# A change to a kernel

A Trainium2 kernel in raw Bass. Each change is traced through the code before it is run; then its result is given, and at the end why.

## The inputs

The reference program's inputs, by name, type and shape:

~~~text
x: float32 [3125, 128]
src: int32 [53125]
dst: int32 [53125]
edge_weight: float32 [53125]
L0_gnn_Wl: float32 [4, 128, 128]
L0_gnn_bl: float32 [4, 128]
L0_gnn_Wr: float32 [4, 128, 128]
L0_gnn_ln_w: float32 [4, 128]
L0_gnn_ln_b: float32 [4, 128]
L1_gnn_W: float32 [128, 128]
L1_gnn_b: float32 [128]
L2_gnn_Wq: float32 [128, 128]
L2_gnn_Wk: float32 [128, 128]
L2_gnn_Wv: float32 [128, 128]
L2_gnn_Wo: float32 [128, 128]
L2_gnn_bo: float32 [128]
L2_gnn_bn1_g: float32 [128]
L2_gnn_bn1_b: float32 [128]
L2_gnn_bn2_g: float32 [128]
L2_gnn_bn2_b: float32 [128]
L2_gnn_W1: float32 [128, 256]
L2_gnn_b1: float32 [256]
L2_gnn_W2: float32 [256, 128]
L2_gnn_b2: float32 [128]
L3_gnn_W: float32 [128, 128]
L3_gnn_b: float32 [128]
~~~

## The kernel

This version passes the check below. Parts that the changes do not touch are left out, as marked.

~~~python
import numpy as np
import concourse.bass as bass
from concourse import mybir
from contextlib import ExitStack, contextmanager
fp32, fp16, bf16, i32 = mybir.dt.float32, mybir.dt.float16, mybir.dt.bfloat16, mybir.dt.int32
ALU = mybir.AluOpType
ACT = mybir.ActivationFunctionType
AX = mybir.AxisListType
N, E, C = 3125, 53125, 128
HEADS, HD = 8, 16
TILE = 125
NT = N // TILE
LANES = 128
CH = -(-E // LANES)
CHP = CH + 24
ROWS, ROWG = 104, CH // 104
NO_NODE = 4000.0
BWN = 25
BW = N // BWN
BKEYS = BWN * NT
SA = 13
BHALF = SA * BWN
BK = 5
AK = 2
DS = 5
DW = 4 * BWN
CHUNK_OFF = 60000
BLK = 500
NBLK = N // BLK
EPS = 1e-5
GRP = 4
NG = CH // GRP
VW = C + HEADS
def tile_edge(t, side):
    p = t / NT
    return E * p + side * 5.0 * (E * p * (1.0 - p)) ** 0.5
def group_tiles(g):
    first, last = g * GRP * LANES, (g + 1) * GRP * LANES
    lo = min([t for t in range(NT) if tile_edge(t + 1, 1) > first] + [NT - 1])
    hi = max(t for t in range(NT) if tile_edge(t, -1) < last)
    return list(range(lo, hi + 1))
GTILES = [group_tiles(g) for g in range(NG)]
assert max(len(ts) for ts in GTILES) <= 2
# ... lines 44 to 49 stand in the diff
class Steps:
    def __init__(self, eng, sem):
        self.eng, self.sem, self.n, self.base = eng, sem, 0, 0
    def done(self, ins):
        ins.then_inc(self.sem, 1)
        self.n += 1
    def wait(self):
        self.eng.wait_ge(self.sem, self.base + self.n)
    def run(self, ins):
        self.done(ins)
        self.wait()
    @contextmanager
    def loop(self, count, per):
        n0, base0 = self.n, self.base
        with self.eng.Fori(0, count) as i:
            self.base = base0 + i * per
            yield i
            assert self.n - n0 == per, (self.n - n0, per)
        self.base = base0
        self.n = n0 + per * count
def load_registers(nc, engine, row, hi, in_range=None):
    _, vals = nc.values_load_multi_w_load_instructions(row, engines=[engine], min_val=0, max_val=hi,
                                                       skip_runtime_bounds_check_because=in_range)
    return vals
def build(nc, x, src, dst, Wl, bl, Wr, ln_w, ln_b, W1g, b1g, Wq, Wk, Wv, Wo, bo, bn1_g, bn1_b,
          bn2_g, bn2_b, W1, b1, W2, b2, W3g, b3g, out):
    ET = mybir.EngineType
    V, S, G, T = nc.vector, nc.scalar, nc.gpsimd, nc.tensor
    dram = lambda name, shape, dt: nc.dram_tensor(name, shape, dt, kind="Internal").ap()
    deg_d = dram("deg_d", (N,), fp32)
    build_table_d = dram("build_table_d", (BW, 4), i32)
    key_d = dram("key_d", (LANES, CHP), fp32)
    sl_d = dram("sl_d", (LANES, CHP), fp32)
    wt_d = dram("wt_d", (C, 10, C), fp32)
    srcidx_d = dram("srcidx_d", (LANES, CHP), i32)
    dstf_d = dram("dstf_d", (LANES, CHP), fp32)
    reldst_d = dram("reldst_d", (LANES, CHP), fp32)
    win_table_d = dram("win_table_d", (1, 128), i32)
    kv_d = dram("kv_d", (N, 2 * C), fp32)
    q_d = dram("q_d", (N, C), fp32)
    counts_d = dram("counts_d", (TILE, (NT - SPILL) * N), fp16)
    ctx = ExitStack()
    with ctx:
        def sb(name, shape, dt, scope=ctx):
            return scope.enter_context(nc.sbuf_tensor(name, shape, dt))
        def sem(name):
            return ctx.enter_context(nc.semaphore(name))
        ps = [ctx.enter_context(nc.psum_tensor(f"bank{i}", [128, 512], fp32)) for i in range(8)]
        ident = sb("ident", [128, 128], fp32)
        alpha = sb("alpha", [128, 8], fp32)
        inv_alpha = sb("inv_alpha", [128, 8], fp32)
        ident_a = sb("ident_a", [128, 5, TILE], bf16)
        eps_t = sb("eps_t", [128, 1], fp32)
# ... lines 103 to 108 left out
        with s1:
# ... lines 110 to 166 left out
            with nc.Block() as block:
                @block.sync
                def _(sp):
                    for rows, arr in ((dst_rows, dst), (src_rows, src)):
                        n3 = (ROWG - 1) * ROWS * LANES
                        sp.dma_start(rows[:, 0:ROWG - 1, :],
# ... lines 173 to 175 left out
                        sp.dma_start(rows[0:full, ROWG - 1, :],
                                     arr[n3:n3 + full * LANES].rearrange("(r p) -> r p", p=LANES)).then_inc(edges_in, 16)
                        rest = E - n3 - full * LANES
                        sp.dma_start(rows[full:full + 1, ROWG - 1, 0:rest],
# ... lines 180 to 308 left out
                def _(pe):
# ... lines 310 to 316 left out
                    for p, rows in ((4, dst_rf), (5, src_rf)):
                        for g in range(ROWG):
                            last = T.transpose(ps[p][:, g * ROWS:(g + 1) * ROWS], rows[:, g, :], ident[0:ROWS, 0:ROWS])
# ... lines 320 to 329 left out
        counts_all = sb("counts_all", [128, NT * N + 3], fp16)
        counts = counts_all[0:TILE, 0:NT * N].rearrange("p (s d) -> p s d", s=NT)
        s2 = ExitStack()
        with s2:
# ... lines 334 to 352 left out
            def late_columns(row, shape, dt=fp32):
                n = int(np.prod(shape))
                at0 = row * N + N - 1125 + (row * N + N - 1125) % 2
                view = counts_all[:, at0:at0 + 2 * n].bitcast(dt)
# ... lines 357 to 398 left out
            with nc.Block() as block:
# ... lines 400 to 427 left out
                def _(dve):
# ... lines 429 to 464 left out
                    def keys(j, w, r, first):
# ... lines 466 to 473 left out
                        if r == 3 and not isinstance(j, int):
                            add_degrees(j - 1, DW)
                    with dve.If(total <= BW):
                        over_windows(dve, ET.DVE, keys)
                        add_degrees(BW // 4 - 1, DW)
                        add_degrees(BW // 4, N - BW // 4 * DW)
                    with dve.Else():
# ... lines 481 to 496 left out
                        add_degrees(BW // 4, N - BW // 4 * DW)
                @block.tensor
                def _(pe):
# ... lines 500 to 509 left out
                    def count(j, w, r, _first):
# ... lines 511 to 514 left out
                        for k in range(BK):
                            pe.wait_ge(pair_ready, w * BK + k + 2)
                            for o, cols in ((a, slice(0, BHALF)), (b, slice(BHALF, BKEYS))):
# ... lines 518 to 520 left out
                        if r == 1 and not isinstance(j, int):
# ... lines 522 to 538 left out
                    with pe.If(total <= BW):
# ... lines 540 to 542 left out
                        degrees(BW // 4, N - BW // 4 * DW)
                    with pe.Else():
# ... lines 545 to 552 left out
                        degrees(BW // 4, N - BW // 4 * DW)
                @block.scalar
                def _(act):
# ... lines 556 to 576 left out
                    def step(j, w, r, first):
                        if not (isinstance(w, int) and w == BW - 1):
# ... lines 579 to 583 left out
                        prepare(0, 0, first[0])
                        over_windows(act, ET.Activation, step, ahead=1)
                    with act.Else():
                        act.wait_ge(windows_out, 32)
                        with act.Fori(0, BW // 2) as j:
                            evacuate(j * 2, 0)
                            evacuate(j * 2 + 1, 1)
                        evacuate(BW - 1, 0)
        PER = {
            "sage": dict(agg_done=1, agg_scaled=1, xt_done=1, xt_copied=1, y_done=1, y_free=1, stats_ready=1,
                         std_ready=1, z_ready=1, relu_ready=1, parts_ready=1, ln_step=3, x0_in=0, out_done=0),
            "sage_res": dict(agg_done=1, agg_scaled=1, xt_done=1, xt_copied=1, y_done=1, y_free=1, stats_ready=2,
                             std_ready=2, z_ready=2, relu_ready=2, parts_ready=1, ln_step=6, x0_in=16, out_done=0),
            "message": dict(agg_done=1, agg_scaled=1, xt_done=0, xt_copied=0, y_done=1, y_free=1, stats_ready=1,
                            std_ready=1, z_ready=2, relu_ready=2, parts_ready=1, ln_step=4, x0_in=0, out_done=0),
            "final": dict(agg_done=1, agg_scaled=1, xt_done=1, xt_copied=1, y_done=1, y_free=1, stats_ready=1,
                          std_ready=1, z_ready=1, relu_ready=1, parts_ready=0, ln_step=4, x0_in=0, out_done=16),
        }
        KINDS = ["sage", "sage", "sage", "sage_res", "message", "final"]
        PIN = [0, 1, 0, 1, 0, 1]
        W_AGG = [0, 1, 2, 3, 8, 9]
        W_SELF = [4, 5, 6, 7, None, 9]
        SEMS = {name: sem(name) for name in PER["sage"]}
        FROM_ONE = ("agg_scaled", "y_free", "y_done", "xt_copied", "out_done")
        def at(name, l, b, k=0):
            before = sum((NBLK + 1) * PER[KINDS[m]][name] for m in range(l)) + (name in FROM_ONE)
            return before + k + b * PER[KINDS[l]][name]
        def wait_before_last(eng, name, l, b):
            if not (isinstance(b, int) and l == b == 0):
                eng.wait_ge(SEMS[name], at(name, l, b) - 1)
        def pipeline(eng, l, early, late, start=None, between=None):
            q = BLK // TILE
            first, second = l % 2, (l + 1) % 2
            if start:
                start()
            else:
                early(0, q, first)
            with eng.Fori(0, NBLK // 2 - 1) as j:
                early(j * 2 + 1, q, second)
                late(j * 2, q, first)
                early(j * 2 + 2, q, first)
                late(j * 2 + 1, q, second)
            early(NBLK - 1, q, second)
            late(NBLK - 2, q, first)
            early(NBLK, (N - NBLK * BLK) // TILE, first)
            late(NBLK - 1, q, second)
            if between:
                between()
            late(NBLK, (N - NBLK * BLK) // TILE, first)
        def over_blocks(eng, body):
            with eng.Fori(0, NBLK) as b:
                body(b, BLK // TILE)
            body(NBLK, (N - NBLK * BLK) // TILE)
        BIAS_STEPS = 9
        counts_saved = sem("counts_saved")
        counts_back = sem("counts_back")
        deg_stored = sem("deg_stored")
        deg_cols = sem("deg_cols")
        has_edge_ready = sem("has_edge_ready")
        deg_step = sem("deg_step")
        def layers(ls):
            sl = ExitStack()
            with sl:
                t = lambda name, shape, dt: sb(name, shape, dt, sl)
                tag = f"_{ls[0]}"
                q = BLK // TILE
                agg_sb = t("agg_sb" + tag, [C, BLK], fp32)
                xt_sb = t("xt_sb" + tag, [C, BLK], fp32)
                z = t("z" + tag, [TILE, q, C], fp32)
                u = t("u" + tag, [TILE, q, C], fp32)
                stats = t("stats" + tag, [TILE, q, 6], fp32)
                mv = t("mv" + tag, [TILE, q, 2], fp32)
                std = t("std" + tag, [TILE, q], fp32)
                rstd = t("rstd" + tag, [TILE, q], fp32)
                lnw = t("lnw" + tag, [TILE, C], fp32)
                lnb = t("lnb" + tag, [TILE, C], fp32)
                x0 = t("x0" + tag, [TILE, q, C], fp32) if 3 in ls else None
                wt = t("wt" + tag, [C, 2, C], fp32)
                ones3 = t("ones3" + tag, [3, TILE], bf16)
                bias = t("bias" + tag, [3, C], fp32)
                bias_rest = t("bias_rest" + tag, [3, C], fp32)
                bias_part = t("bias_part" + tag, [3, 3, C], bf16)
                bias_row = t("bias_row" + tag, [3, C], bf16)
                bias_rows = t("bias_rows" + tag, [3, q, C], bf16)
                bias_step = sem("bias_step" + tag)
                layer_in = sem("layer_in" + tag)
                stats_taken = sem("stats_taken" + tag)
                agg_ps, xt_ps, y_ps = ps[0:2], ps[2:4], ps[4:6]
                LOADS = {"sage": 5, "sage_res": 5, "message": 2, "final": 3}
                loaded = lambda l: 16 * sum(LOADS[KINDS[m]] for m in ls if m <= l)
                w_S = lambda name: SEMS[name]
                with nc.Block() as block:
                    @block.tensor
                    def _(pe):
                        def sums(l, b, nt, p, sources=range(NT)):
                            pin, w = parts[PIN[l]], nt * TILE
                            if sources[0] == 0:
# ... lines 681 to 687 stand in the diff
                                    last = T.matmul(agg_ps[p][:, 0:w], pin[:, s, part, :], counts[:, s, bass.ds(b * BLK, w)],
                                                    start=(s + part == 0), stop=(s + part == NT))
                            if sources[-1] < NT - 1:
                                return
                            last.then_inc(w_S("agg_done"), 1)
                            if W_SELF[l] is not None:
                                wait_before_last(pe, "xt_copied", l, b)
                                for j in range(nt):
                                    for part in range(2):
                                        last = T.matmul(xt_ps[p][:, j * TILE:(j + 1) * TILE], pin[:, b * q + j, part, :],
                                                        ident_a[0:TILE, min(l, 4), :], start=(part == 0), stop=(part == 1))
                                last.then_inc(w_S("xt_done"), 1)
                        def project(l, b, nt, p):
                            own = W_SELF[l] is not None
                            wait_before_last(pe, "y_free", l, b)
                            pe.wait_ge(layer_in, loaded(l))
                            if own:
                                pe.wait_ge(bias_step, BIAS_STEPS * (ls.index(l) + 1))
                                T.matmul(y_ps[p][0:TILE, 0:nt * C], ones3[:, :],
                                         bias_rows[:, 0:nt, :].rearrange("p j c -> p (j c)"), start=True, stop=False, skip_group_check=True)
                                pe.wait_ge(w_S("xt_copied"), at("xt_copied", l, b, 1))
                            pe.wait_ge(w_S("agg_scaled"), at("agg_scaled", l, b, 1))
                            for j in range(nt):
                                y = y_ps[p][0:TILE, j * C:(j + 1) * C]
                                cols = slice(j * TILE, (j + 1) * TILE)
                                if own:
                                    T.matmul(y, xt_sb[:, cols], wt[:, 1, :], start=False, stop=False, skip_group_check=True)
                                last = T.matmul(y, agg_sb[:, cols], wt[:, 0, :], start=not own, stop=True, skip_group_check=own)
                            last.then_inc(w_S("y_done"), 1)
                        if ls[0] == 0:
                            pe.sem_inc(w_S("y_done"), 1)
                        ahead = 4 * q
                        for l in ls:
                            pipeline(pe, l, lambda b, nt, p: sums(l, b, nt, p), lambda b, nt, p: project(l, b, nt, p),
                                     (lambda: sums(l, 0, q, l % 2, range(ahead, NT))) if l > ls[0] else None,
                                     (lambda: sums(l + 1, 0, q, (l + 1) % 2, range(ahead))) if l < ls[-1] else None)
                    @block.scalar
                    def _(act):
                        def take_own(l, b, nt, p):
                            if W_SELF[l] is not None:
                                w = nt * TILE
                                act.wait_ge(w_S("xt_done"), at("xt_done", l, b, 1))
                                act.wait_ge(w_S("y_done"), at("y_done", l, b))
                                S.copy(xt_sb[:, 0:w], xt_ps[p][:, 0:w]).then_inc(w_S("xt_copied"), 1)
                        def finish(l, b, nt, p):
                            pout, kind = parts[1 - PIN[l]], KINDS[l]
                            tiles = bass.ds(b * q, nt)
                            z_, u_ = z[:, 0:nt, :], u[:, 0:nt, :]
                            def std_of(k):
                                act.wait_ge(w_S("stats_ready"), at("stats_ready", l, b, k))
                                S.activation(std[:, 0:nt], mv[:, 0:nt, 1], ACT.Sqrt, bias=eps_t[0:TILE, 0:1]).then_inc(w_S("std_ready"), 1)
                            if kind == "sage":
                                std_of(1)
# ... lines 741 to 746 left out
                            if kind == "final":
# ... lines 748 to 755 left out
                            if kind != "final":
# ... lines 757 to 763 left out
                    def _(dve):
# ... lines 765 to 779 left out
                        def finish(l, b, nt, p):
                            pin, pout, kind = parts[PIN[l]], parts[1 - PIN[l]], KINDS[l]
# ... lines 782 to 799 left out
                            if kind != "final":
# ... lines 801 to 813 left out
                                dve.wait_ge(w_S("x0_in"), at("x0_in", l, b, 16))
                                dve.wait_ge(w_S("relu_ready"), at("relu_ready", l, b, 1))
                                st.run(V.tensor_tensor(u_, u_, x0[:, 0:nt, :], ALU.add))
                            if kind == "message":
                                dve.wait_ge(w_S("parts_ready"), at("parts_ready", l, b))
                                for j in range(nt):
                                    last = V.scalar_tensor_tensor(z[:, j, :], lnw[:, :], has_edge[:, bass.ds(b * q + j, 1)], y(j),
                                                                  ALU.mult, ALU.add)
                                last.then_inc(w_S("z_ready"), 1)
                                V.memset(stats[:, 0, 0:1], 0.0).then_inc(w_S("y_free"), 1)
                            if kind in ("message", "final"):
                                dve.wait_ge(w_S("relu_ready"), at("relu_ready", l, b, 1))
                                if kind == "final":
                                    V.memset(stats[:, 0, 0:1], 0.0).then_inc(w_S("y_free"), 1)
                                    dve.wait_ge(w_S("out_done"), at("out_done", l, b))
                                st.run(V.tensor_tensor(z_, pin[:, tiles, 0, :], pin[:, tiles, 1, :], ALU.add))
                                st.run(V.scalar_tensor_tensor(u_, z_, 1.0 / ALPHA_LN, u_, ALU.mult, ALU.add))
                            statistics(lambda j: u[:, j, :], PER[kind]["std_ready"])
                            normalize(lambda j: u[:, j, :]).then_inc(w_S("z_ready"), 1)
                            if kind == "final":
                                return
                            dve.wait_ge(w_S("relu_ready"), at("relu_ready", l, b, 2))
                            V.scalar_tensor_tensor(pout[:, tiles, 1, :], z_, ALPHA_LN, pout[:, tiles, 0, :],
                                                   ALU.mult, ALU.subtract).then_inc(w_S("parts_ready"), 1)
                        if ls[0] == 0:
                            dve.sem_inc(w_S("agg_scaled"), 1)
                            dve.sem_inc(w_S("y_free"), 1)
                        V.memset(ones3[:, :], 1.0)
                        for n, l in enumerate(ls):
                            if KINDS[l] == "message":
                                dve.wait_ge(deg_cols, 16)
                                V.tensor_scalar(has_edge[:, :], has_edge[:, :], 1.0, None, ALU.min).then_inc(has_edge_ready, 1)
                                dve.wait_ge(has_edge_ready, 1)
                            dve.wait_ge(layer_in, loaded(l))
                            if W_SELF[l] is not None:
                                bias_st = Steps(dve, bias_step)
                                bias_st.n = BIAS_STEPS * n
                                part = [bias_part[:, i, :] for i in range(3)]
                                bias_st.run(V.tensor_copy(part[0], bias[:, :]))
                                bias_st.run(V.tensor_tensor(bias_rest[:, :], bias[:, :], part[0], ALU.subtract))
                                bias_st.run(V.tensor_copy(part[1], bias_rest[:, :]))
                                bias_st.run(V.tensor_tensor(bias_rest[:, :], bias_rest[:, :], part[1], ALU.subtract))
                                bias_st.run(V.tensor_copy(part[2], bias_rest[:, :]))
                                bias_st.run(V.tensor_scalar(bias_row[:, :], part[0], ident[0:3, 0:1], None, ALU.mult))
                                for i in (1, 2):
                                    bias_st.run(V.scalar_tensor_tensor(bias_row[:, :], part[i], ident[0:3, i:i + 1], bias_row[:, :],
                                                                   ALU.mult, ALU.add))
                                bias_st.run(V.tensor_copy(bias_rows[:, :, :], bias_row[:, :].unsqueeze(1).to_broadcast([3, q, C])))
                                assert bias_st.n == BIAS_STEPS * (n + 1)
                            pipeline(dve, l, lambda b, nt, p: scale(l, b, nt, p), lambda b, nt, p: finish(l, b, nt, p))
                    @block.sync
                    def _(sp):
                        if ls[0] == 0:
# ... lines 867 to 874 stand in the diff
                            sp.dma_start(wt[:, 0, :], wt_d[:, W_AGG[l], :]).then_inc(layer_in, 16)
                            if W_SELF[l] is None:
                                sp.dma_start(lnw[:, :], b1g.unsqueeze(0).to_broadcast([TILE, C])).then_inc(layer_in, 16)
                            else:
                                sp.dma_start(wt[:, 1, :], wt_d[:, W_SELF[l], :]).then_inc(layer_in, 16)
                                sp.dma_start(bias[:, :], (bl[l, :] if l < 4 else b3g).unsqueeze(0).to_broadcast([3, C])).then_inc(layer_in, 16)
                            if l < 4:
                                sp.dma_start(lnw[:, :], ln_w[l, :].unsqueeze(0).to_broadcast([TILE, C])).then_inc(layer_in, 16)
                                sp.dma_start(lnb[:, :], ln_b[l, :].unsqueeze(0).to_broadcast([TILE, C])).then_inc(layer_in, 16)
                            if l == 0:
# ... lines 885 to 891 stand in the diff
                                    sp.dma_start(x0[:, 0:nt, :], x[bass.ds(b * BLK, nt * TILE), :].rearrange("(t p) c -> p t c", p=TILE)
                                                 ).then_inc(w_S("x0_in"), 16)
                                over_blocks(sp, body)
                            if KINDS[l] == "final":
                                def body(b, nt):
                                    sp.wait_ge(w_S("z_ready"), at("z_ready", l, b, 1))
                                    sp.dma_start(out[bass.ds(b * BLK, nt * TILE), :].rearrange("(t p) c -> p t c", p=TILE),
                                                 z[:, 0:nt, :]).then_inc(w_S("out_done"), 16)
                                over_blocks(sp, body)
                                sp.wait_ge(w_S("out_done"), at("out_done", l, NBLK, 16))
        layers([0, 1, 2, 3, 4])
        arena_at = [SPILL * N + 16 - (SPILL * N) % 16]
        def carve(shape, dt=fp32):
            lanes, dims = shape[0], shape[1:]
            n = 2 * int(np.prod(dims))
            view = counts_all[0:lanes, arena_at[0]:arena_at[0] + n].bitcast(dt)
            arena_at[0] += n + (-n) % 16
            assert arena_at[0] <= NT * N + 3
            names = "abcde"[:len(dims)]
            if len(dims) == 1:
                return view
            return view.rearrange(f"p ({' '.join(names)}) -> p {' '.join(names)}", **{k: d for k, d in zip(names, dims)})
        Q = carve([TILE, NT + 1, C])
        acc = carve([TILE, NT + 1, VW])
        arena_mid = arena_at[0]
        x2 = parts[1]
        def transposed(pe, out_ps, tiles, nt):
            for j in range(nt):
                for part in range(2):
                    last = T.matmul(out_ps[:, j * TILE:(j + 1) * TILE], x2[:, tiles + j, part, :], ident_a[0:TILE, 4, :],
                                    start=(part == 0), stop=(part == 1))
            return last
        def blocks():
            for b in range(NBLK + 1):
                yield b, b * BLK, min(BLK, N - b * BLK), b * (BLK // TILE), min(BLK, N - b * BLK) // TILE
        def column(ap):
            return ap.unsqueeze(1)
        wo = sb("wo", [C, C], fp32)
        bcol6 = sb("bcol6", [C, 11], fp32)
        cols_in = sem("cols_in")
        s5 = ExitStack()
        with s5:
            t = lambda name, shape, dt: sb(name, shape, dt, s5)
            RING = 4
            kv = carve([LANES, RING, GRP, 2 * C])
            prod = carve([LANES, GRP, C])
            VA = [carve([LANES, GRP, VW]) for _ in range(2)]
            ohT = [carve([TILE, 2, GRP, LANES]) for _ in range(2)]
            oh16 = parts_all[0][:, :, :, :].rearrange("p t h c -> p (t h c)")[:, 0:4 * GRP * 2 * TILE].rearrange(
                "p (r k n) -> p r k n", r=4, k=GRP)
            oh32 = [t(f"oh32_{i}", [LANES, GRP, 2 * TILE], fp32) for i in range(2)]
            iota_n = t("iota_n", [LANES, 2 * TILE], fp16)
            ident_h = t("ident_h", [LANES, LANES], fp16)
# ... lines 945 to 949 left out
            dst_l = t("dst_l", [LANES, CH], fp32)
            qidx = t("qidx", [LANES, CH], i32)
            qidx_f = t("qidx_f", [LANES, CH], fp32)
            win_start = t("win_start", [LANES, NT], fp32)
            rel_all = t("rel_all", [LANES, NT], fp32)
            att_in = sem("att_in")
            acc_step = sem("acc_step")
            q_out_done = sem("q_out_done")
            att_consts = sem("att_consts")
            kv_in = [sem(f"kv_in{i}") for i in range(RING)]
            pool_waits = sem("pool_waits")
            prod_ready = sem("prod_ready")
            score_sum = sem("score_sum")
            score_ready = sem("score_ready")
            a_ready = sem("a_ready")
            va_ready = sem("va_ready")
            oh_ready = sem("oh_ready")
            tr_done = sem("tr_done")
            ohT_ready = sem("ohT_ready")
            qe_done = sem("qe_done")
            oh32_ready = sem("oh32_ready")
            seg_done = sem("seg_done")
            tile_taken = sem("tile_taken")
            gen_idx = sem("gen_idx")
            gen_in = sem("gen_in")
            gen_score = sem("gen_score")
            gen_a = sem("gen_a")
            gen_oh = sem("gen_oh")
            gen_seg = sem("gen_seg")
            gen_added = sem("gen_added")
            arena_at[0] = arena_mid
            s4 = ExitStack()
            with s4:
                wkvq = carve([C, 3, C])
                hn_T = [carve([C, BLK]) for _ in range(2)]
                x2T = parts_all[0][:, :, :, :].rearrange("p t h c -> p (t h c)").bitcast(fp32)
                kv_out = [carve([TILE, 4, 2 * C]) for _ in range(2)]
                bst = carve([C, NBLK + 1, 6])
                bmv = carve([C, 2])
                bcol = carve([C, 8])
                bn_in = sem("bn_in")
                xb_done = sem("xb_done")
                xb_taken = sem("xb_taken")
                xb_stats = sem("xb_stats")
                bn_step = sem("bn_step")
                bn_var = sem("bn_var")
                bn_std = sem("bn_std")
                bn_ready = sem("bn_ready")
                hn_ready = sem("hn_ready")
                qkv_done = sem("qkv_done")
                kv_copied = sem("kv_copied")
                q_copied = sem("q_copied")
                kv_out_done = [sem("kv_out_done0"), sem("kv_out_done1")]
# ... lines 1003 to 1009 stand in the diff
                        for i, w in enumerate((Wk, Wv, Wq)):
                            sp.dma_start(wkvq[:, i, :], w).then_inc(bn_in, 16)
                        sp.dma_start(bcol[:, 0:1], column(bn1_g)).then_inc(bn_in, 16)
                        sp.dma_start(bcol[:, 1:2], column(bn1_b)).then_inc(bn_in, 16)
                        for b, d0, w, t0, nt in blocks():
                            sp.wait_ge(kv_copied, t0 + nt)
                            sp.dma_start(kv_d[d0:d0 + w, :].rearrange("(t p) c -> p t c", p=TILE),
                                         kv_out[b % 2][:, 0:nt, :]).then_inc(kv_out_done[b % 2], 16)
                        sp.wait_ge(kv_out_done[0], 16 * (NBLK // 2 + 1))
                        sp.wait_ge(kv_out_done[1], 16 * (NBLK // 2))
                    @block.gpsimd
                    def _(pool):
                        G.iota(iota_n[:, :], pattern=[[1, 2 * TILE]], base=0, channel_multiplier=0,
# ... lines 1023 to 1029 stand in the diff
                    def _(pe):
                        for b, d0, w, t0, nt in blocks():
                            if b >= 2:
                                pe.wait_ge(xb_taken, b - 1)
                            transposed(pe, ps[b % 2], t0, nt).then_inc(xb_done, 1)
                        for b, d0, w, t0, nt in blocks():
                            if b == 0:
                                pe.wait_ge(bn_in, 80)
                            pe.wait_ge(hn_ready, b + 1)
                            for j in range(nt):
                                tile = t0 + j
                                hn = hn_T[b % 2][:, j * TILE:(j + 1) * TILE]
                                if tile >= 3:
                                    pe.wait_ge(kv_copied, tile - 2)
                                    pe.wait_ge(q_copied, tile - 2)
                                T.matmul(ps[2 + tile % 3][0:TILE, 0:2 * C], hn, wkvq[:, 0:2, :].rearrange("p w c -> p (w c)"),
                                         start=True, stop=True)
                                T.matmul(ps[5 + tile % 3][0:TILE, 0:C], hn, wkvq[:, 2, :], start=True, stop=True).then_inc(qkv_done, 1)
                    @block.vector
                    def _(dve):
                        st = Steps(dve, bn_step)
                        for b, d0, w, t0, nt in blocks():
                            dve.wait_ge(xb_taken, b + 1)
                            V.bn_stats(bst[:, b, :], x2T[:, d0:d0 + w]).then_inc(xb_stats, 1)
                        dve.wait_ge(xb_stats, NBLK + 1)
                        V.bn_aggr(bmv[:, :], bst[:, :, :].rearrange("p b s -> p (b s)")).then_inc(bn_var, 1)
                        dve.wait_ge(bn_var, 1)
                        dve.wait_ge(bn_std, 1)
                        dve.wait_ge(bn_in, 80)
                        st.run(V.reciprocal(bcol[:, 3:4], bcol[:, 2:3]))
                        st.run(V.tensor_tensor(bcol[:, 4:5], bcol[:, 3:4], bcol[:, 0:1], ALU.mult))
                        st.run(V.tensor_tensor(bcol[:, 6:7], bmv[:, 0:1], bcol[:, 4:5], ALU.mult))
                        V.tensor_tensor(bcol[:, 5:6], bcol[:, 1:2], bcol[:, 6:7], ALU.subtract).then_inc(bn_ready, 1)
                        V.memset(Q[:, NT, :], 0.0)
                        V.tensor_copy(ident_h[:, :], ident[:, :])
                        dve.wait_ge(att_in, 64)
                        st = Steps(dve, acc_step)
                        st.run(V.tensor_scalar(qidx_f[:, :], dst_l[:, :], float(N - 1), None, ALU.min))
                        st.run(V.tensor_copy(qidx[:, :], qidx_f[:, :]))
                        for b, d0, w, t0, nt in blocks():
                            for j in range(nt):
                                dve.wait_ge(qkv_done, t0 + j + 1)
                                V.tensor_scalar(Q[:, t0 + j, :], ps[5 + (t0 + j) % 3][0:TILE, 0:C], 1.0 / float(np.sqrt(HD)),
                                                None, ALU.mult).then_inc(q_copied, 1)
                    @block.scalar
                    def _(act):
                        for b, d0, w, t0, nt in blocks():
                            act.wait_ge(xb_done, b + 1)
                            S.copy(x2T[:, d0:d0 + w], ps[b % 2][:, 0:w]).then_inc(xb_taken, 1)
                        act.wait_ge(bn_var, 1)
                        S.activation(bcol[:, 2:3], bmv[:, 1:2], ACT.Sqrt, bias=eps_t[:, 0:1]).then_inc(bn_std, 1)
                        act.wait_ge(bn_ready, 1)
                        act.wait_ge(xb_taken, NBLK + 1)
# ... lines 1083 to 1285 left out
                            if g:
                                take_tiles(g - 1)
                        take_tiles(NG - 1)
                    with act.Else():
                        with act.Fori(0, CH) as c:
                            act.wait_ge(gen_score, c + 1)
                            S.activation(VA[0][:, 0, C:VW], score[0][:, 0:HEADS], ACT.Exp).then_inc(gen_a, 1)
        arena_at[0] = arena_mid
        s6 = ExitStack()
        with s6:
            t = lambda name, shape, dt: sb(name, shape, dt, s6)
            wvT = [carve([C, BLK]) for _ in range(2)]
            h2T = parts_all[0][:, :, :, :].rearrange("p t h c -> p (t h c)").bitcast(fp32)
            rden = carve([TILE, NT, HEADS])
            w1 = t("w1", [C, 2 * C], fp32)
            w2 = t("w2", [C, 2, C], fp32)
            hn = t("hn", [C, BLK], fp32)
            hid = [t(f"hid{i}", [C, 2, BLK], fp32) for i in range(2)]
            arena_at[0] = (NT - 1) * N + 16 - (NT - 1) * N % 16
            u = [carve([TILE, BLK // TILE, C]) for _ in range(2)]
            bst = t("bst6", [C, NBLK + 1, 6], fp32)
            bmv = t("bmv6", [C, 2], fp32)
            bcol = bcol6
            b2_added = sem("b2_added")
            stats = t("stats6", [TILE, 4, 6], fp32)
            mv = t("mv6", [TILE, 4, 2], fp32)
            std = t("std6", [TILE, 4], fp32)
            rstd = t("rstd6", [TILE, 4], fp32)
            ff_in = sem("ff_in")
            rden_step = sem("rden_step")
            wv_ready = sem("wv_ready")
            wvt_done = sem("wvt_done")
            wvt_copied = sem("wvt_copied")
            h2_done = sem("h2_done")
            h2_copied = sem("h2_copied")
            h2_stats = sem("h2_stats")
            bn2_step = sem("bn2_step")
            bn2_var = sem("bn2_var")
            bn2_std = sem("bn2_std")
            bn2_ready = sem("bn2_ready")
            hn2_ready = sem("hn2_ready")
            hid_done = sem("hid_done")
            hid_copied = sem("hid_copied")
            ff_done = sem("ff_done")
            u_ready = sem("u_ready")
            u_stats = sem("u_stats")
            u_std = sem("u_std")
            u_normed = sem("u_normed")
            hi_ready = sem("hi_ready")
            u_step = sem("u_step")
            with nc.Block() as block:
                @block.sync
                def _(sp):
# ... lines 1339 to 1346 stand in the diff
                        pe.wait_ge(wv_ready, b + 1)
                        if b >= 2:
                            pe.wait_ge(wvt_copied, b - 1)
                        for j in range(nt):
                            last = T.transpose(ps[b % 2][:, j * TILE:(j + 1) * TILE], acc[:, t0 + j, 0:C], ident[0:TILE, 0:TILE])
                        last.then_inc(wvt_done, 1)
                    def hidden(b, w):
                        pe.wait_ge(hn2_ready, b + 1)
                        if b:
                            pe.wait_ge(hid_copied, b)
                        for j in range(2):
                            last = T.matmul(ps[4 + j][:, 0:w], w1[:, j * C:(j + 1) * C], hn[:, 0:w], start=True, stop=True)
                        last.then_inc(hid_done, 1)
                    every = list(blocks())
                    turn(0, 4, 0)
                    for b, d0, w, t0, nt in every:
                        if b < NBLK:
                            turn(b + 1, every[b + 1][4], every[b + 1][3])
                        pe.wait_ge(wvt_copied, b + 1)
                        if b >= 2:
                            pe.wait_ge(h2_copied, b - 1)
                        for j in range(nt):
                            o = ps[2 + b % 2][:, j * TILE:(j + 1) * TILE]
                            T.matmul(o, wo[:, :], wvT[b % 2][:, j * TILE:(j + 1) * TILE], start=True, stop=False)
                            for part in range(2):
                                last = T.matmul(o, x2[:, t0 + j, part, :], ident_a[0:TILE, 4, :], start=False, stop=(part == 1))
                        last.then_inc(h2_done, 1)
                    pe.wait_ge(ff_in, 32)
                    hidden(0, BLK)
                    for b, d0, w, t0, nt in every:
                        if b < NBLK:
                            hidden(b + 1, every[b + 1][2])
                        pe.wait_ge(hid_copied, b + 1)
                        if b >= 2:
                            pe.wait_ge(u_ready, b - 1)
                        for j in range(nt):
                            y = ps[6 + b % 2][0:TILE, j * C:(j + 1) * C]
                            cols = slice(j * TILE, (j + 1) * TILE)
                            T.matmul(y, hid[b % 2][:, 0, cols], w2[:, 0, :], start=True, stop=False)
                            T.matmul(y, hid[b % 2][:, 1, cols], w2[:, 1, :], start=False, stop=False)
                            last = T.matmul(y, h2T[:, d0 + j * TILE:d0 + (j + 1) * TILE], ident[:, :], start=False, stop=True)
                        last.then_inc(ff_done, 1)
                @block.scalar
                def _(act):
                    act.wait_ge(b2_added, 1)
                    every = list(blocks())
                    def copy_turned(b, w):
                        act.wait_ge(wvt_done, b + 1)
                        if b >= 2:
                            act.wait_ge(h2_done, b - 1)
                        S.copy(wvT[b % 2][:, 0:w], ps[b % 2][:, 0:w]).then_inc(wvt_copied, 1)
                    copy_turned(0, BLK)
                    for b, d0, w, t0, nt in every:
# ... lines 1400 to 1489 left out
def kernel(**inputs):
# ... lines 1491 to 1498 left out
    out = nc.dram_tensor("out", (N, C), fp32, kind="ExternalOutput").ap()
    build(nc, *args, out)
    return run_bass_kernel_spmd(nc, [arrays], core_ids=[0]).results[0]["out"]
~~~

## The check

Each version is built for the chip and then run in the instruction-level simulator with its race detector on. The run must end, and the outputs must be finite and agree with the reference within bounds. A version can fail by a data race, a semaphore race, a deadlock, NaN or inf, wrong values, a read of memory that it has not written, or a refusal by the build. The simulator fills memory that was never written with NaN and refuses most reads of bytes that still belong to an earlier tile.

## Change 1, to the kernel above

~~~diff
--- before.py
+++ after.py
@@ -44,6 +44,7 @@
 FIRST_OF = [min(g for g in range(NG) if t in GTILES[g]) for t in range(NT)]
 LAST_OF = [max(g for g in range(NG) if t in GTILES[g]) for t in range(NT)]
 SPILL = 15
+SPRAY = (slice(0, 112), slice(112, TILE))
 ALPHA_LN = 4096.0
 LN_BOUND = 11.4
 FIRSTS_CLAMPED = "a first chunk is a minimum over chunk numbers from 0, and at most CH - 1 by its last step"
@@ -681,7 +682,7 @@
                                 wait_before_last(pe, "agg_scaled", l, b)
                             for s in sources:
                                 if KINDS[l] == "final" and s == NT - 1 and isinstance(b, int) and b == 0:
-                                    pe.wait_ge(counts_back, 32)
+                                    pe.wait_ge(counts_back, 64)
                                 if l > ls[0] and s % q == 0:
                                     pe.wait_ge(w_S("parts_ready"), at("parts_ready", l - 1, s // q, 1))
                                 for part in range(2):
@@ -867,8 +868,9 @@
                             sp.sem_inc(w_S("out_done"), 1)
                             sp.dma_start(deg_d.unsqueeze(0), inv_deg[0:1, 0:N]).then_inc(deg_stored, 16)
                         else:
-                            sp.dma_start(counts_all[0:TILE, (NT - 1) * N:NT * N],
-                                         counts_d[:, (NT - 1 - SPILL) * N:(NT - SPILL) * N]).then_inc(counts_back, 16)
+                            for rows in SPRAY:
+                                sp.dma_start(counts_all[rows, (NT - 1) * N:NT * N],
+                                             counts_d[rows, (NT - 1 - SPILL) * N:(NT - SPILL) * N]).then_inc(counts_back, 16)
                         for l in ls:
                             if l > ls[0]:
                                 sp.wait_ge(w_S("parts_ready"), at("parts_ready", l, 0))
@@ -885,7 +887,8 @@
                                 sp.wait_ge(deg_stored, 16)
                                 sp.dma_start(has_edge[:, :], deg_d.rearrange("(t p) -> p t", p=TILE), allow_slow_non_contiguous=True
                                              ).then_inc(deg_cols, 16)
-                                sp.dma_start(counts_d, counts_all[0:TILE, SPILL * N:NT * N]).then_inc(counts_saved, 16)
+                                for rows in SPRAY:
+                                    sp.dma_start(counts_d[rows, :], counts_all[rows, SPILL * N:NT * N]).then_inc(counts_saved, 16)
                             if KINDS[l] == "sage_res":
                                 def body(b, nt):
                                     sp.wait_ge(w_S("parts_ready"), at("parts_ready", l, b))
@@ -1003,7 +1006,7 @@
                 with nc.Block() as block:
                     @block.sync
                     def _(sp):
-                        sp.wait_ge(counts_saved, 16)
+                        sp.wait_ge(counts_saved, 32)
                         for tile, source in ((wtab[0:1, :], win_table_d), (srcidx[:, :], srcidx_d), (reldst[:, :], reldst_d),
                                              (dst_l[:, :], dstf_d[:, 0:CH])):
                             sp.dma_start(tile, source).then_inc(att_in, 16)
@@ -1023,7 +1026,7 @@
                                allow_small_or_imprecise_dtypes=True)
                         G.iota(win_start[:, :], pattern=[[-TILE, NT]], base=0, channel_multiplier=0,
                                allow_small_or_imprecise_dtypes=True)
-                        pool.wait_ge(counts_saved, 16)
+                        pool.wait_ge(counts_saved, 32)
                         G.memset(acc[:, :, :], 0.0)
                         G.memset(oh32[1][:, :, :], 0.0)
                     @block.tensor
@@ -1339,8 +1342,9 @@
                     sp.dma_start(w1[:, :], W1).then_inc(ff_in, 16)
                     sp.dma_start(w2[:, :, :], W2.rearrange("(j f) c -> f j c", j=2)).then_inc(ff_in, 16)
                     sp.wait_ge(h2_copied, NBLK + 1)
-                    sp.dma_start(counts_all[0:TILE, SPILL * N:(NT - 1) * N], counts_d[:, 0:(NT - 1 - SPILL) * N]).then_inc(counts_back, 16)
-                    sp.wait_ge(counts_back, 16)
+                    for rows in SPRAY:
+                        sp.dma_start(counts_all[rows, SPILL * N:(NT - 1) * N],
+                                     counts_d[rows, 0:(NT - 1 - SPILL) * N]).then_inc(counts_back, 16)
                 @block.tensor
                 def _(pe):
                     def turn(b, nt, t0):
~~~

### Trace

1. Hunks in order, no judgement.
 - Line 44: `SPRAY = (slice(0, 112), slice(112, TILE))`, that is rows 0..111 and 112..124.
 - Line 681: the PE wait on `counts_back` in `sums` goes from 32 to 64.
 - Line 867: the reload of tile 24 of `counts_all` from `counts_d` becomes two DMAs, each +16 on `counts_back`.
 - Line 885: the save of tiles 15..24 to `counts_d` becomes two DMAs, each +16 on `counts_saved`.
 - Lines 1003 and 1023: the SP and Pool waits on `counts_saved` go from 16 to 32.
 - Line 1339: the reload of tiles 15..23 becomes two DMAs on `counts_back`, and the line `sp.wait_ge(counts_back, 16)` after it is removed.

2. Shapes and bounds of the split. Rows 0:112 and 112:125 partition the 125 rows with no gap or overlap. `counts_d` is (125, 10*3125) = (125, 31250) in fp16. The save reads `counts_all[rows, 46875:78125]`, width 31250, which matches `counts_d[rows, :]`. The late reload has 75000-46875 = 28125 columns against `(25-1-15)*3125` = 28125. The tile 24 reload has 3125 columns against 28125:31250 of `counts_d`. All are fp16 to fp16 without cast, and the partition stays in dim 0. A row is at most 62500 bytes, below the 64 KiB row size of the descriptor warning. The Trainium skill page on DMA picks the largest k up to 16 that divides the slowest dim: 112 gives 16 engines and 13 gives 13, where 125 gave 5. The operands are legal, and nothing is allocated.

3. Does `counts_saved` still mean that the whole save is finished? Two DMAs of +16 total 32, and both altered waits ask for 32. Neither wait can be met by one DMA alone. Pool's `G.memset(acc[:, :, :], 0.0)` lies behind its wait, and SP's loads into `wkvq` lie behind SP's wait. This closes at the full total.

4. Is another s4 write into the saved region unguarded? `bst` is carved from `counts_all` past column 46875, and DVE's `V.bn_stats(bst[:, b, :], ...)` waits only on `xb_taken`. Its lanes include those that the save reads. The save is issued for l == 0, and after it SP issues `wt[:, 0, :]` for l == 1, a 128-partition load that uses all 16 engines. DVE runs `dve.wait_ge(layer_in, loaded(l))` for l = 1..4, and the total asked for can be met only when that load is complete. The DMA page states that a semaphore increment is strongly ordered after every earlier write from its SDMA engine. With all 16 engines counted, both parts of the save have been written before DVE leaves layer 1. The `bn_stats` write comes much later in DVE's own stream. Closed by that `layer_in` wait.

5. `counts_back` total. The two DMAs in s6 give 32 and the two in the last call of `layers` give 32 more, 64 in all. The call of `layers` with layer 5 is among lines left out; the `else` branch of `if ls[0] == 0` and the `final` kind show what it does. PE's wait of 64 needs all four DMAs. No subset meets it, so two reloads in flight on one semaphore do not make that wait ambiguous. It can also be reached, because SP issues all four without waiting on layer 5's PE work. No hang here.

6. Overwriting hazards of the late reload. It still follows `sp.wait_ge(h2_copied, NBLK + 1)`, with 7 blocks. PE's `turn` reads of `acc` come before the h2 matmuls that the copies depend on. `u` in s6 starts at `(NT - 1) * N` or later, so it lies in tile 24, outside columns 46875..75000. The changed DMAs cover the same columns as before, only in two row groups. Nothing new here.

7. Who waits for the late reload now? Before the change SP executed:
 `sp.dma_start(counts_all[0:TILE, SPILL * N:(NT - 1) * N], ...).then_inc(counts_back, 16)`
 `sp.wait_ge(counts_back, 16)`
 The wait held SP inside the s6 block until tiles 15..23 had landed, so the block's end carried that completion on to the later PE code. After the change SP only issues the two DMAs and reaches the end of its printed stream. On `counts_back` the completion then shows nowhere except in PE's wait of 64.

8. Trace of PE in layer 5, with `ls = [5]`, q = 4, `first = 1` and `start` None. `pipeline` calls `early(0, 4, 1)`, which is `sums(5, 0, 4, 1)` over s = 0..24.
 - s = 0: `l > ls[0]` is 5 > 5, false, so there is no `parts_ready` wait. The matmul reads `counts[:, 0, 0:500]`, resident since the counts were built.
 - s = 14: columns 43750..44249, still below the reload.
 - s = 15: columns 46875..47374. The condition `s == NT - 1` is 15 == 24, false. No wait precedes `T.matmul(agg_ps[p][:, 0:w], pin[:, s, part, :], counts[:, s, bass.ds(b * BLK, w)], ...)`.
 - s = 23: columns 71875..72374, again no wait.
 - s = 24: `pe.wait_ge(counts_back, 64)`, after 9 reloaded tiles have been read in two parts each.
 The wait of 64 guards tile 24 only; for tiles 15..23 it comes too late.

9. Can another PE wait order those reads? At the head of `sums`, `wait_before_last(pe, "agg_scaled", l, b)` concerns the consumer of the aggregate, and DVE's work does not depend on the reload. The `layer_in` wait, which step 4 used through the 128-row `wt` load, is in `project`. `pipeline` runs `early(0)` and then `early(1)` before `late(0)`, so PE meets `layer_in` only after these reads. The same argument therefore does not rescue them.

10. Can the end of the s6 block order them? The printed code does not rely on a block end to finish a DMA: the save issued in the first `layers` call is awaited explicitly by SP and Pool in s4, and s4's SP ends with `sp.wait_ge(kv_out_done[0], ...)` and `sp.wait_ge(kv_out_done[1], ...)`. The Trainium skill says a DMA's data has landed once its full semaphore count has arrived; an issued DMA implies nothing. Lines 1400 to 1489 are left out and could hold another wait, but no printed line does. Elapsed time during the feed-forward phase is not an ordering.

11. Weighing. The splits are in bounds, the totals 32 and 64 are exact, and nothing deadlocks. The one fault is the removed SP wait: DMA writes of `counts_all` columns 46875..74999 and PE reads of them at s = 15..23, block 0 of layer 5, have no order between them. The bytes were written earlier by other tensors of the arena, so stale values could follow, but the unordered pair itself is met first by the race detector. The forecast is a data race between the SP reload and the final layer's first aggregation.

Verdict before the run: it fails with a data race (chance of passing: 9 in 100).

### Result

The version failed with a data race.

~~~text
RaceCondition: Single-core race (core 0)
READ(counts_all) without proper synchronization with prior op WRITE(counts_all) that updates counts_back to 16, but this READ only waited on counts_back >= 0. The prior op is SDMA packets on HWDGE queue of SP (qSPDynamicHW) engines 0,1,2,3,4,5,6,7,8,9,10,11,12,13,14,15 (#78 on engine 0).
Prior Instruction I-15512 :  SP DMACopy wait:S[h2_copied]>=7 out=[dt.float16@counts_all_set+46875:[[78128, 112], [1, 28125]]] in=[dt.float16@counts_d_set:[[31250, 112], [1, 28125]]] queue=qSPDynamicHW mode=Copy oob_is_err=True cce_op=AluOpType.bypass single_packet=False ant_dge_precooked=True  update:S[counts_back]+=16
Current Instruction I-16109 :  PE Matmult out=[dt.float32@bank1_set:[[512, 128], [1, 500]]] in=[dt.float16@counts_all_set+46875:[[78128, 125], [1, 500]], dt.float16@parts1_set+3840:[[6400, 125], [1, 128]]] start_tensor_calc=False stop_tensor_calc=False tile_size=(128, 128) tile_position=(0, 0) 
~~~

## Trying a fix

Steps 7 and 8 found it: SP's unawaited DMA I-15512 writes rows 0:112 from column 46875, and PE's I-16109 reads that column at s = 15 with `counts_back >= 0`. SP must again await the reload, now at 32, covering tiles 15 to 23 before the block ends.

~~~diff
--- before.py
+++ after.py
@@ -1346,4 +1346,5 @@
                         sp.dma_start(counts_all[rows, SPILL * N:(NT - 1) * N],
                                      counts_d[rows, 0:(NT - 1 - SPILL) * N]).then_inc(counts_back, 16)
+                    sp.wait_ge(counts_back, 32)
                 @block.tensor
                 def _(pe):
~~~

SP now leaves the block only after both late parts have added 16 each, as the passing kernel did with one DMA. The tile 24 increments are issued after this wait, so 32 is unambiguous and PE's 64 stays reachable. The remaining risk is a second fault hidden behind this one, in the split save or its changed engine spread; steps 3 and 4 make that unlikely. Chance of passing: 92 in 100.

The patched version passed the check.

The run confirms the race is gone and that 32 on `counts_back` is reached; the patched version was not run on a chip. It cures the fault, giving up any overlap of the late reload with SP's later issues and PE's s = 0 to 14. "SP must again await the reload" is too strong: by the code, PE's wait of 64, moved to `s == SPILL`, would serve too, though that was not run. That the tile 24 increments follow rests on a left-out call.

## Why change 1 failed

The rule that decides the case is on the Trainium skill's DMA page: once a DMA's full semaphore count has arrived its data has landed, and a smaller count does not show that. Before the change, SP's `sp.wait_ge(counts_back, 16)` held the end of the s6 block until the late reload was in, so PE's layer 5 code came after it. A chip is exposed to stale reads too; how often the feed-forward time would hide them was not run.

The trace in hindsight. Step 8 decided it: at s = 15, `15 == 24, false`, so the read is unguarded. Steps 7 and 9 hold as well: the removed SP wait was the order, and `layer_in` comes too late.

Recounted: `NBLK + 1` = 7; 10·3125 = 31250; 9·3125 = 28125; 23·3125 = 71875; `u` starts at 75008; the four reload DMAs total 64; layers 0 and 1 need 160 on `layer_in`.

The results settle step 10's doubt: whatever the left-out lines hold, neither they nor the block end ordered the DMA that nobody awaited, while the block end did carry SP's wait on to PE in the patched version. Steps 5 and 8 took `ls = [5]` from a left-out call; bank1 and `parts1` in the message agree with it. The splits and the `counts_saved` totals stand unchanged in the patched version, which passed.

To carry over. When a DMA wait on an issuing queue is removed and a consumer's wait is raised instead, find the consumer's first read of any reloaded byte. That wait, or another order that covers the DMA, must come before that read, not only before the last tile.
